# A change to a kernel

A Trainium2 kernel in raw Bass. Each change is traced through the code before it is run; then its result is given, and at the end why.

## The inputs

From the reference program:

~~~python
kernel_name = 'mk_adaln_d1_jaxref_r2_5b31fd'
~~~

The reference program's inputs, by name, type and shape:

~~~text
L0_attn_x: float32 [4, 2048, 512]
L0_attn_Wq: float32 [512, 512]
L0_attn_bq: float32 [512]
L0_attn_Wk: float32 [512, 512]
L0_attn_bk: float32 [512]
L0_attn_Wv: float32 [512, 512]
L0_attn_bv: float32 [512]
L0_attn_Wo: float32 [512, 512]
L0_attn_bo: float32 [512]
L0_ffn_w_gate: float32 [1408, 512]
L0_ffn_w_up: float32 [1408, 512]
L0_ffn_w_down: float32 [512, 1408]
L0_c: float32 [4, 512]
L0_wmod: float32 [512, 3072]
~~~

## The kernel

This version passes the check below. Parts that the changes do not touch are left out, as marked.

~~~python
from contextlib import ExitStack
import concourse.bass as bass
from concourse import mybir
ALU = mybir.AluOpType
ACT = mybir.ActivationFunctionType
AX = mybir.AxisListType
F32 = mybir.dt.float32
F16 = mybir.dt.float16
I32 = mybir.dt.int32
U32 = mybir.dt.uint32
P = 128
B, L, D = 4, 2048, 512
# ... lines 13 to 342 left out
                    pe.wait_ge(wmod_loaded[k], 16)
                for c in range(KC):
                    for k in range(2):
                        last = pe.matmul(mm[k][32 * k:32 * k + B, :], con["c_silu"][:, c, :], wmod[:, c, k * D:(k + 1) * D],
                                         start=c == 0, stop=c == KC - 1)
                last.then_inc(mod_ready, 1)
                pe.wait_ge(consts_ready, 1)
                turn(0, range(0, 2))
                pe.wait_ge(mod_done, 2)
                for s in range(2):
                    lanes = slice(32 * s, 32 * s + B)
                    for c in range(KC):
                        last = pe.transpose((pst, nps)[s][:, c * B:(c + 1) * B], mods[lanes, c * P:(c + 1) * P], con["ident"][lanes, lanes])
                last.then_inc(modT_ready, 1)
                turn(0, range(2, KC))
                pe.wait_ge(proj_lo, 1)
                for n in range(BLOCKS):
                    if n == 0:
                        query(0, 0)
                        turn(1, range(0, 2))
                        query(0, 1)
                        turn(1, range(2, KC))
                    else:
                        if n + 1 < BLOCKS:
                            turn(n + 1, range(0, 2))
                        query(n, 0)
                        if n + 1 < BLOCKS:
                            turn(n + 1, range(2, KC))
                        query(n, 1)
                    if n >= 2:
                        turn_norms(n - 2)
                    query(n, 2)
                    query(n, 3)
                for n in (BLOCKS - 2, BLOCKS - 1):
                    turn_norms(n)
def queries_of(t):
    return min(P, NQ - t * P)
def fetch_queries(pool, scratch, con, early, h):
    q_rows = scratch["q"].rearrange("b l (h r) -> (b l h) r", r=HD)
    u = h % 2
    need(pool, early["q_cut"], h - 1)
    for t in range(QT):
        n = queries_of(t)
        pool.indirect_dma_start(early["q_sel"][u][0:n, t, :], None, q_rows,
                                bass.IndirectOffsetOnAxis(ap=con["chosen"][0:n, t, h:h + 1], axis=0))\
            .then_inc(early["q_in"][u], 16)
def cut_queries(pool, early, h):
    u = h % 2
    sel, split = early["q_sel"][u], early["q_split"][u]
    pool.wait_ge(early["q_in"][u], (h // 2 + 1) * 16 * QT)
    need(pool, early["q_turned"], h - 1)
    pool.tensor_copy(split[:, :, 0:2 * HD].rearrange("p t (k r) -> p t k r", k=2),
                     sel[:, :, :].unsqueeze(2).to_broadcast([P, QT, 2, HD])).then_inc(early["q_high"], 1)
    pool.wait_ge(early["q_high"], h + 1)
    pool.tensor_tensor(split[:, :, 2 * HD:3 * HD], sel[:, :, :], split[:, :, 0:HD], ALU.subtract).then_inc(early["q_cut"], 1)
def bridge_views(early):
    k_max = [t[0:KROWS, 0:L // 2].bitcast(F16) for t in early["bridge"]]
    k_exp = [t[0:KROWS + 2, L // 2:L].bitcast(F16) for t in early["bridge"]]
    v_tok = [t[:, L:L + TILES * VCOLS].rearrange("p (t r) -> p t r", r=VCOLS) for t in early["bridge"]]
    return k_max, k_exp, v_tok
def keys_values(nc, keep, io, scratch, con, proj, h_hi, h_lo, early, ahead):
    BLOCKS = B * L // N
    PER_B = L // N
    ORDER = [BLOCKS - 2, BLOCKS - 1] + list(range(BLOCKS - 2))
    GROUPS = 2 * KC
    BITS = 31
    W = L // 2
    LOW = 32
    LOW_BITS = 5
    HIGH = -(-NQ // LOW)
    PARTS = 8
    QH = BH // PARTS
    SLOTS = HIGH * LOW
    CHOOSE = GROUPS + 4
    MODS = GROUPS
    RANK = 5 * GROUPS + 4
    MARK = 6 * GROUPS + 5
    SUM_AT = {MARK + 2 * p + 3 - p % 2: p for p in range(PARTS)}
    LIST = MARK + 25
    WARM = 11 * GROUPS + 4
# ... lines 423 to 429 stand in the diff
    LOAD_IN = {{3: 2, ONE_BANK: 11, ONE_BANK + 1: 14}.get(k, HALF_OF[k - 2] + 1): k for k in range(2, UNITS)}
    STEPS_AT = {}
    for k, half in HALF_OF.items():
        for step in range(8):
            STEPS_AT.setdefault(half * KC - KC + step if k in SLOW else half * KC + step // 2, []).append((k, step))
    with ExitStack() as stack:
        m = Memory(nc, stack)
        k32 = m.sb("k32", [P, KC, N], F32)
        k_hi = m.sb("k_hi", [P, KC, N], F16)
        k_lo = m.sb("k_lo", [P, KC, N], F16)
        v32 = m.sb("v32", [P, H, TB, VCOLS], F32)
        zeros = m.sb("zeros", [P, D], F32)
        spare = m.sb("t_spare", [P, 3 * W], F32)
        bv = early["bv"]
        bk = m.sb("bk", [P, KC], F32)
        mods = m.sb("mods2", [P, D], F32)
        sgn = m.sb("sgn", [P, D], F32)
        mag = m.sb("mag", [P, D], F32)
        raw = m.sb("raw", [P, D], F32)
        work = early["bridge"]
        f_src = [m.sb("f_src", [P, FF], F32), spare[:, 0:FF], m.sb("t_r", [P, W], F32)]
        f_amax, f_scale, f_inv = (m.sb(f"f_{k}", [P, FF // BLK], F32) for k in ("amax", "scale", "inv"))
        f_mg = m.sb("f_magic", [P, FF], F32)
        f_quant = m.sb("f_quant", [P, FF], F32)
        f_rows = [m.sb(f"f_row_{k}", [P, FF], F16) for k in ("hi", "lo")]
        f_hi, f_lo = ([m.sb(f"f_{k}", [P, FC, P], F16),
                       spare[:, FF + at:FF + at + FF // 2].bitcast(F16).rearrange("p (c n) -> p c n", n=P)]
                      for k, at in (("hi", 0), ("lo", FF // 2)))
        nrm, a, e = (spare[:, k * W:(k + 1) * W] for k in range(3))
        r = f_src[2]
        ones = m.sb("t_ones", [P, W], F32)
        pair = m.sb("t_pair", [P, P], F16)
        shift = m.sb("t_shift", [P, P], F32)
        best = m.sb("t_best", [P, 1], I32)
        trial = m.sb("t_trial", [P, 1], I32)
        count = m.sb("t_count", [P, 1], F16)
        enough = m.sb("t_enough", [P, 1], I32)
        left = m.sb("t_left", [P, 1], F32)
        slotT = m.sb("l_slotT", [P, TILES, BH], F32)
        high_i = m.sb("l_high_i", [P, TILES, BH], I32)
        low_i = m.sb("l_low_i", [P, TILES, BH], I32)
        high = m.sb("l_high", [P, PARTS, TILES, QH], F16)
        low = m.sb("l_low", [P, PARTS, TILES, QH], F16)
        row_i = m.sb("l_row_i", [P, TILES, QH], I32)
        row = m.sb("l_row", [P, TILES, QH], F16)
        base_i = m.sb("l_base_i", [P, BH], I32)
        base = m.sb("l_base", [P, BH], F32)
        row_at = [m.sb(f"l_row_at{u}", [P, TILES, HIGH, QH], F16) for u in range(2)]
        low_at = [w[:, :].bitcast(F16).rearrange("p (c q t h) -> p c q t h", c=LOW, q=2, t=TILES) for w in work]
        k_max, k_exp, v_tok = bridge_views(early)
        top4 = m.sb("top4", [P, QT - 1, 4], F32)
        exp_try = m.sb("exp_try", [P, 1], F32)
        blocks_of = m.sb("l_blocks", [HIGH * QH, PARTS, QH, LOW], F16)
        lists = m.sb("l_lists", [BH, SLOTS], F16)
        mm = [m.ps(f"mm{k}", [P, D]) for k in range(4)]
        c_ps = m.ps("c_ps", [P, N])
        g_ps = [m.ps(f"g_ps{k}", [P, N]) for k in range(2)]
        bias_loaded, ones_set, zeros_set = keep.sem("bias_loaded"), keep.sem("ones_set"), keep.sem("zeros_set")
        h_in = keep.sems("h_in", 2)
        k_ready, v_ready, k_done, v_done = keep.sem("k_ready"), keep.sem("v_ready"), keep.sem("k_done"), keep.sem("v_done")
        khi_done, klo_done, k_stored, v_stored = (keep.sem("khi_done"), keep.sem("klo_done"), keep.sem("k_stored"),
                                                  keep.sem("v_stored"))
        wmod_in, mod2_ready, mod2_step, mod2_done, mod_stored = (
            keep.sems("wmod_in", 2), keep.sem("mod2_ready"), keep.sem("mod2_step"), keep.sem("mod2_done"), keep.sem("mod_stored"))
        f_loaded, f_step, f_read, f_done = keep.sems("f_loaded", 2), keep.sem("f_step"), keep.sem("f_read"), keep.sem("f_done")
        f_turned, fhi_done, flo_done, f_stored = (keep.sem("f_turned"), keep.sem("fhi_done"), keep.sem("flo_done"),
                                                  keep.sems("f_stored", 2))
        nrm_loaded, pairs_set = keep.sem("nrm_loaded"), keep.sem("pairs_set")
        tried, counted, summed_up, settled = keep.sem("tried"), keep.sem("counted"), keep.sem("summed_up"), keep.sem("settled")
        pick_step, offset_ready, slot_done, slot_turned = (keep.sem("pick_step"), keep.sem("offset_ready"),
                                                           keep.sem("slot_done"), keep.sem("slot_turned"))
        rows_set, list_step, marked, high_set = keep.sem("l_rows_set"), keep.sem("l_step"), keep.sem("l_marked"), keep.sem("l_high_set")
        summed, taken, list_moved, list_in, list_turned = (keep.sem("l_summed"), keep.sem("l_taken"), keep.sem("l_moved"),
                                                           keep.sem("l_in"), keep.sem("l_turned"))
        warm_taken, warm_copied, warm_scored, warm_max = (keep.sem("warm_taken"), keep.sem("warm_copied"), keep.sem("warm_scored"),
                                                          keep.sem("warm_max"))
        warm_gathered, warm_top, warm_rows, ones_of_k = (keep.sem("warm_gathered"), keep.sem("warm_top"), keep.sem("warm_rows"),
                                                         keep.sem("ones_of_k"))
        (wk_hi, wk_lo), (wv_hi, wv_lo) = proj[1:3]
        o_blocks = scratch["o"].rearrange("b (j t p) d -> (b j) p t d", t=TB, p=P)
# ... lines 510 to 534 left out
        def unit_at(s, g):
            return UNIT_IN.get((s * GROUPS + g) // KC)
        def last_unit(s, g):
            return UNIT_IN.get((s * GROUPS + g) // KC - 1)
        def turned_unit(s, g):
            return UNIT_IN.get((s * GROUPS + g) // KC - 2)
        with nc.Block() as block:
            @block.sync
            def _(sp):
# ... lines 544 to 561 left out
                def store_unit(i):
                    u = buffer_of(i)
                    sp.wait_ge(f_turned, 32 * (i + 1))
                    for part, t in ((0, f_hi[u]), (1, f_lo[u])):
                        if is_down(i):
                            sp.dma_start(scratch["dn"][part].rearrange("p c (r n) -> r p c n", n=P)[i - GATE_UNITS],
                                         t[:, :, :]).then_inc(f_stored[u], 16)
                        else:
                            for w in range(2):
                                sp.dma_start(scratch["gu"][part, w].rearrange("p c (r n) -> r p c n", n=P)[i],
                                             t[:, w * KC:(w + 1) * KC, :]).then_inc(f_stored[u], 16)
                def next_unit(s, g):
                    i = LOAD_IN.get((s * GROUPS + g) // KC)
                    if i is not None:
                        load_unit(i)
                def done_unit(s, g):
                    if turned_unit(s, g) is not None:
                        store_unit(turned_unit(s, g))
                    if last_unit(s, g) is not None:
                        turn_unit(last_unit(s, g))
                def store_keys(s):
                    b, j = divmod(ORDER[s], PER_B)
                    sp.wait_ge(klo_done, s + 1)
                    for part, t in ((0, k_hi), (1, k_lo)):
                        sp.dma_start(scratch["k"][part, b].rearrange("(c p) l -> p c l", p=P)[:, :, j * N:(j + 1) * N],
                                     t[:, :, :]).then_inc(k_stored, 16)
                def store_values(s):
                    b, j = divmod(ORDER[s], PER_B)
                    sp.wait_ge(v_done, s * TB + 2 * TB)
                    sp.dma_start(scratch["v"][b].rearrange("h p t r -> p h t r")[:, :, j * TB:(j + 1) * TB, :],
                                 v32[:, :, :, :]).then_inc(v_stored, 16)
                def load_h(s):
                    sp.wait_ge(v_ready, (s - 1) * TB)
                    for part, t in ((0, h_hi[s % 2]), (1, h_lo[s % 2])):
                        sp.dma_start(t[:, :, :], scratch["h"][part, ORDER[s]]).then_inc(h_in[s % 2], 16)
                load_unit(0)
                sp.dma_start(bk[:, :], io["bk"]).then_inc(bias_loaded, 16)
                sp.dma_start(bv[:, :], io["bv"].unsqueeze(0).to_broadcast([P, D])).then_inc(bias_loaded, 16)
                for k in range(2):
                    sp.dma_start(nrm[k * BH:(k + 1) * BH, :], scratch["nrm"].rearrange("b h l -> (b h) l")[:, k * W:(k + 1) * W])\
                      .then_inc(nrm_loaded, 16)
                load_unit(1)
                for k in range(2):
                    at = 2 * (k + 1) * D
                    sp.dma_start(work[k][:, :].rearrange("p (k n) -> p k n", k=KC),
                                 io["wmod"].rearrange("(k p) n -> p k n", p=P)[:, :, at:at + 2 * D]).then_inc(wmod_in[k], 16)
                sp.wait_ge(zeros_set, 1)
                def load_key_rows(tiles, sems, h):
                    for k, part in enumerate((0, 1, 0)):
                        sp.dma_start(tiles[h][k * HD:(k + 1) * HD, :], scratch["k"][part, 0, h * HD:(h + 1) * HD, :]).then_inc(sems[h], 16)
                for s in range(BLOCKS):
                    next_unit(s, 0)
                    if 1 <= s < BLOCKS - 1:
                        load_h(s + 1)
                    if s == 11:
                        sp.wait_ge(k_stored, 32 * s)
                        load_key_rows(k_max, early["km_in"], 0)
                    if s == 13:
                        load_key_rows(k_exp, early["ke_in"], 0)
                    if s == 14:
                        load_key_rows(k_max, early["km_in"], 1)
                    if s == 14:
                        sp.wait_ge(v_stored, 16 * (s - 1))
                        sp.dma_start(v_tok[0][:, :, :], scratch["v"][0, 0]).then_inc(early["v_in"][0], 16)
                    if s >= 1:
                        store_values(s - 1)
                    next_unit(s, KC)
                    if 1 <= s < 1 + PER_B:
                        sp.dma_start(o_blocks[s - 1], zeros[:, :].unsqueeze(1).to_broadcast([P, TB, D]))\
                          .then_inc(con["o_zeroed"], 16)
                    if s * GROUPS < max(SUM_AT) <= (s + 1) * GROUPS:
                        sp.wait_ge(taken, PARTS)
                        for h in range(QH):
                            sp.dma_start(list_blocks[h], blocks_of[h:HIGH * QH:QH, :, h, :]).then_inc(list_moved, 16)
                        sp.wait_ge(list_moved, 16 * QH)
                        sp.dma_start(lists[:, :], scratch["list"]).then_inc(list_in, 16)
                    done_unit(s, 0)
                    store_keys(s)
                    if s == 3:
                        sp.wait_ge(mod2_done, 4)
                        for n in range(4):
                            sp.dma_start(scratch["mod"][:, 2 + n, :], mods[32 * n:32 * n + B, :]).then_inc(mod_stored, 16)
                    done_unit(s, KC)
                store_unit(UNITS - 1)
                store_values(BLOCKS - 1)
                sp.wait_ge(k_stored, 32 * BLOCKS)
                sp.wait_ge(v_stored, 16 * BLOCKS)
                sp.wait_ge(mod_stored, 16 * 4)
                for u in range(2):
                    sp.wait_ge(f_stored[u], 16 * stores_through(max(k for k in range(UNITS) if buffer_of(k) == u)))
            @block.gpsimd
            def _(pool):
                pool.iota(row_i[:, :, :], pattern=[[P, TILES], [0, QH]], base=0, channel_multiplier=1).then_inc(rows_set, 1)
                for b in range(B):
                    pool.iota(base_i[:, b * H:(b + 1) * H], pattern=[[1, H]], base=b * L * H, channel_multiplier=0)\
                        .then_inc(rows_set, 1)
                def scale_unit(i):
                    n = columns(i)
                    pool.wait_ge(f_read, i + 1)
                    pool.tensor_tensor(blocks(f_quant[:, 0:n]), blocks(f_quant[:, 0:n]), per_block(f_scale[:, 0:n // BLK], n // BLK),
                                       ALU.mult).then_inc(f_done, 1)
                for u in range(2):
                    pool.memset(early["q_sel"][u][:, :, :], 0.0).then_inc(early["q_zero"], 1)
                for s in range(BLOCKS):
                    if unit_at(s, 0) is not None:
                        scale_unit(unit_at(s, 0))
                    if s == 10:
                        pool.wait_ge(early["q_zero"], 2)
                        pool.wait_ge(early["listed"], 2)
                    if 10 <= s < 13:
                        fetch_queries(pool, scratch, con, early, s - 10)
                    pool.wait_ge(khi_done, s + 1)
                    pool.tensor_tensor(k_lo[:, :, :], k32[:, :, :], k_hi[:, :, :], ALU.subtract).then_inc(klo_done, 1)
                    if unit_at(s, KC) is not None:
                        scale_unit(unit_at(s, KC))
                    if 10 <= s < 13:
                        cut_queries(pool, early, s - 10)
            @block.vector
            def _(ve):
                def quantise(i, step):
                    n = columns(i)
                    nb = n // BLK
                    src, mg = source_of(i)[:, 0:n], f_mg[:, 0:n]
                    amax, scale, inv = f_amax[:, 0:nb], f_scale[:, 0:nb], f_inv[:, 0:nb]
                    if step == 0:
                        ve.wait_ge(f_loaded[i % 2], 16 * loads_through(i))
                    else:
                        ve.wait_ge(f_step, i * F_STEPS + step)
                    if step == 0:
                        ve.tensor_reduce(amax, blocks(src), AX.X, ALU.max, apply_absolute_value=True).then_inc(f_step, 1)
                    elif step == 1:
                        need(ve, f_done, i)
                        ve.tensor_scalar(scale, amax, 1.0 / 6.0, 1e-12, ALU.mult, ALU.max).then_inc(f_step, 1)
                    elif step == 2:
                        ve.reciprocal(inv, scale).then_inc(f_step, 1)
                    elif step == 3:
                        ve.scalar_tensor_tensor(out=blocks(src), in0=blocks(src), scalar=TIE_DOWN,
                                                in1=per_block(inv, nb), op0=ALU.mult, op1=ALU.mult).then_inc(f_step, 1)
                    elif step == 4:
                        ve.tensor_scalar(mg.bitcast(I32), src.bitcast(I32), EXP_BITS, None, ALU.bitwise_and).then_inc(f_step, 1)
                    elif step == 5:
                        ve.tensor_scalar(mg, mg, 1.0, ROUND, ALU.max, ALU.mult).then_inc(f_step, 1)
                    elif step == 6:
                        ve.tensor_tensor(src, src, mg, ALU.add).then_inc(f_step, 1)
                    else:
                        need(ve, flo_done, i)
                        ve.tensor_tensor(f_quant[:, 0:n], src, mg, ALU.subtract).then_inc(f_read, 1)
                def low_of_unit(i):
                    n = columns(i)
                    ve.wait_ge(fhi_done, i + 1)
                    ve.scalar_tensor_tensor(out=f_rows[1][:, 0:n], in0=f_quant[:, 0:n], scalar=F_UP, in1=f_rows[0][:, 0:n],
                                            op0=ALU.mult, op1=ALU.subtract).then_inc(flo_done, 1)
                def take_mod(n):
                    if n == 0:
                        ve.wait_ge(mod2_ready, 1)
                    lanes = slice(32 * n, 32 * n + B)
                    src, out = g_ps[0][lanes, :], mods[lanes, :]
                    if n == 1:
                        ve.tensor_copy(out, src).then_inc(mod2_done, 1)
                    elif n == 2:
                        ve.tensor_scalar(out, src, 1.0, None, ALU.add).then_inc(mod2_done, 1)
                    else:
                        at = 4 * (n // 3)
                        ve.tensor_scalar(sgn[lanes, :], src, 0.0, 0.5, ALU.is_ge, ALU.subtract).then_inc(mod2_step, 1)
                        ve.tensor_copy(raw[lanes, :], src).then_inc(mod2_step, 1)
                        ve.wait_ge(mod2_step, at + 2)
                        ve.scalar_tensor_tensor(out=mag[lanes, :], in0=raw[lanes, :], scalar=-1.0, in1=raw[lanes, :],
# ... lines 729 to 1062 left out
def attend(nc, keep, scratch, con, ffn, early, ahead, shared, banks, then):
# ... lines 1064 to 1078 left out
    with ExitStack() as stack:
# ... lines 1080 to 1126 left out
        with nc.Block() as block:
            @block.sync
            def _(sp):
                f_front, f_run = then["sync"](sp, o_divided, o_stored)
                def load_k_max(h, u):
                    need(sp, max_ready, h * CH - CH)
                    for k, part in enumerate((0, 1, 0)):
                        sp.dma_start(k_max[u][k * HD:(k + 1) * HD, :], k_d[part][h]).then_inc(km_in[u], 16)
                def load_k_exp(h, u):
                    need(sp, s_ready, h * STEPS - STEPS)
                    for k, part in enumerate((0, 1, 0)):
# ... lines 1138 to 1456 left out
def feed_forward(nc, keep, io, scratch, con, proj, ffn, early, shared, banks):
# ... lines 1458 to 1824 left out
    def tensor(pe, divided):
# ... lines 1826 to 1867 left out
        def down(t):
            need(pe, z_done, t)
            for k, (c0, n) in enumerate(T2_CHUNKS):
# ... lines 1871 to 2003 left out
~~~

## The check

Each version is built for the chip and then run in the instruction-level simulator with its race detector on. The run must end, and the outputs must be finite and agree with the reference within bounds. A version can fail by a data race, a semaphore race, a deadlock, NaN or inf, wrong values, a read of memory that it has not written, or a refusal by the build. The simulator fills memory that was never written with NaN and refuses most reads of bytes that still belong to an earlier tile.

## Change 1, to the kernel above

~~~diff
--- before.py
+++ after.py
@@ -423,7 +423,7 @@
     GATE_UNITS = FF // P
     UNITS = GATE_UNITS + B
     F_STEPS = 7
-    UNIT_IN = {h: k for k, h in enumerate((0, 1, 4, 6, 8, 10, 18, 19, 21, 22, 24, 25, 27, 28, 30))}
+    UNIT_IN = {h: k for k, h in enumerate((0, 1, 4, 6, 8, 10, 17, 18, 20, 21, 23, 24, 26, 27, 29))}
     HALF_OF = {k: h for h, k in UNIT_IN.items()}
     ONE_BANK = 6
     SLOW = range(2, ONE_BANK)
~~~

### Trace

1. Inventory. The single hunk alters `UNIT_IN`: units 0 to 5 keep halves 0, 1, 4, 6, 8, 10; units 6 to 14 move from 18, 19, 21, 22, 24, 25, 27, 28, 30 to 17, 18, 20, 21, 23, 24, 26, 27, 29. Derived from it are `HALF_OF`, `LOAD_IN`, `STEPS_AT`, `unit_at`, `last_unit` and `turned_unit`. Touched through them are the `f_*` buffers, `spare`, `scratch["gu"]`, `scratch["dn"]`, and, among the semaphores, `f_loaded`, `f_step`, `f_read`, `f_done`, `fhi_done`, `flo_done`, `f_turned`, `f_stored`. No tile, shape or bank changes.

2. Sizes. `B, L, D = 4, 2048, 512`; `mm` is `[P, D]`, and `UNITS = GATE_UNITS + B` is 15 by the length of the list, so `FF` is 1408 and `GATE_UNITS` 11. KC is 4 (512/128), `GROUPS` 8. Sixteen blocks fit the passing list: its last half, 30, lies in s = 15, giving halves 0 to 31.

3. Does `LOAD_IN` lose a unit through a key collision? New keys: unit 2 at 1, unit 3 at 2, 4 at 5, 5 at 7, 6 at 11, 7 at 14, 8 at 18, 9 at 19, 10 at 21, 11 at 22, 12 at 24, 13 at 25, 14 at 27. All are distinct, and every load comes before its unit's half. Unit 6 is loaded at half 11 and worked at 17; unit 7 at 14 and 18. No load is dropped.

4. Does the earlier unit 6 meet the list sums? `MARK` is 53, `SUM_AT` ends at group 69, and unit 6's steps sit at groups 68 to 71. On SP in s = 8, `sp.wait_ge(taken, PARTS)` is passed before `done_unit(8, ...)`; `last_unit` there asks for halves 15 and 16, both empty. Unit 6 is turned at half 18 (s = 9) and stored at half 19. The printed lines give no cycle. The vector body that interleaves the two is left out.

5. Could Pool hang in s = 10? Its order becomes `scale_unit(8)`, wait `listed` 2, fetch 0, `k_lo`, `scale_unit(9)`, cut 0. `scale_unit(8)` waits `f_read` 9, produced at groups 80 to 83; unit 9 waits `f_read` 10, groups 84 to 87. Both lie before `WARM` = 92. In s = 11 unit 10 (groups 92 to 95) precedes cut 1, while cut 0 is already done. The printed lines show no cycle; ScalarE's part is left out.

6. Middle trip of the SP stages. Unit 8 at half 20: turned at half 21 by `done_unit(10, KC)`, stored at half 22 by `done_unit(11, 0)`. The consecutive pairs keep their spacing, so each stage still runs once here.

7. Last trip. Formerly unit 14 at half 30 was turned at half 31, and its store would have been at half 32, outside the loop; `store_unit(UNITS - 1)` after the loop supplied it. Now unit 14 is at half 29: turned at half 30, `done_unit(15, 0)`. At half 31, `done_unit(15, KC)` evaluates `UNIT_IN.get(31 - 2)` = 14, so `store_unit(14)` runs inside the loop. Then `last_unit` asks for half 30, which is empty, and the loop ends.

8. Does the closing call then store unit 14 twice? Nothing guards it: `store_unit(UNITS - 1)` follows directly. Unit 14 is presumably a down unit (index 3 of 4), so each call issues two DMAs to `scratch["dn"][part]...[3]`, giving four DMAs over two destinations.

9. Does a wait order the two writes of each destination? The only wait in `store_unit` is `sp.wait_ge(f_turned, 32 * (i + 1))`, 480, already satisfied at the first call. No `f_stored` wait stands between the calls. The Trainium skill's DMA page says two DMAs through the same engine or queue are not ordered for their writes; only the completion semaphore orders them. So the second write to the same DRAM bytes is unordered with the first, though the bytes are equal.

10. Does the ending repair it? `sp.wait_ge(f_stored[u], 16 * stores_through(...))` presumably counts each unit once (its body is left out), while 32 extra increments arrive on `f_stored[u]`. The wait can then be met by a mixture of first and second stores. The second store may also still be writing when the block ends, against later readers of `dn`. That is a further, semaphore-side fault, met after the duplicate write.

11. Weighing. The load schedule and the printed order of the middle trips hold. The duplicate store of unit 14 is certain on every schedule and comes before the ambiguous final wait. Values would be the same either way, so wrong numbers are unlikely. The forecast is a data race on `scratch["dn"]`, with a semaphore race on `f_stored` as the runner-up.

Verdict before the run: it fails with a data race (chance of passing: 8 in 100).

### Result

The version failed with a data race.

~~~text
RaceCondition: Single-core race (core 0)
WRITE(dn_d) without proper synchronization with prior op WRITE(dn_d) that updates f_stored0 to 624, but this WRITE only waited on f_stored0 >= 608. Both are SDMA packets (numbered per (queue, engine) ring, over the whole run, in the order their producers registered them): prior is packets on HWDGE queue of SP (qSPDynamicHW) engines 0,1,2,3,4,5,6,7,8,9,10,11,12,13,14,15 (#298 on engine 0); current is packets on HWDGE queue of SP (qSPDynamicHW) engines 0,1,2,3,4,5,6,7,8,9,10,11,12,13,14,15 (#300 on engine 0): same ring (engine 0), but no packet from #298 up to (not including) #300 carries DMB or [cut]
Prior Instruction I-2947 :  SP DMACopy wait:S[f_turned]>=480 out=[dt.float16@dn_d_set+384:[[512, 1408], [1, 1], [1, 128]]] in=[dt.float16@f_hi_set:[[1408, 128], [128, 11], [1, 128]]] queue=qSPDynamicHW mode=Copy oob_is_err=True cce_op=AluOpType.bypass single_packet=False ant_dge_precooked=False  update:S[f_stored0]+=16
Current Instruction I-2950 :  SP DMACopy wait:S[f_turned]>=480 out=[dt.float16@dn_d_set+384:[[512, 1408], [1, 1], [1, 128]]] in=[dt.float16@f_hi_set:[[1408, 128], [128, 11], [1, 128]]] queue=qSPDynamicHW mode=Copy oob_is_err=True cce_op=AluOpType.bypass single_packet=False ant_dge_precooked=False  update:S[f_stored0]+=16
~~~

## Trying a fix

Steps 7 to 9 found it: I-2947 and I-2950 are part 0 of unit 14, sent by the loop and by `store_unit(UNITS - 1)`; `+384` is row block 3. A simple repair leaves one store. The loop now supplies it, so the closing call goes; `store_values(BLOCKS - 1)` remains single.

~~~diff
--- before.py
+++ after.py
@@ -643,5 +643,4 @@
                             sp.dma_start(scratch["mod"][:, 2 + n, :], mods[32 * n:32 * n + B, :]).then_inc(mod_stored, 16)
                     done_unit(s, KC)
-                store_unit(UNITS - 1)
                 store_values(BLOCKS - 1)
                 sp.wait_ge(k_stored, 32 * BLOCKS)
~~~

Unit 14 is still turned at half 30 and stored at half 31, now once, so both parts have a single write and `f_stored0` gets no extra 32. The final wait likely counts each unit once and then covers exactly that store. The remaining risk is a second fault from the shifted units in the left-out vector and scalar bodies; since the run reached the last store before the report, that weighs little. Chance of passing: 90 in 100.

The patched version passed the check.

The run confirms that one store of unit 14 suffices in the simulator (the patched version was not run on a chip). The patch cures the fault and gives up nothing of the change. Two wordings need correcting: "`+384` is row block 3" is a block of 128 columns, index 3 of `r` in `p c (r n)`; "the last store" is the last unit store, since `store_values(BLOCKS - 1)` follows. The try rested on the left-out vector and scalar bodies and, for the final wait, on the left-out body of `stores_through`.

## Why change 1 failed

By the DMA page of the Trainium skill, a later write on the same queue is not ordered after an earlier one; the completion semaphore orders them. Before the change, unit 14's loop store fell at half 32, past the last trip, so the closing call was its only store.

Harm on a chip is unclear: both writes carry the same bytes, but if `stores_through`, whose body is left out, counts each unit once, the final wait could pass with a store unfinished.

The trace in hindsight. The first forecast, a data race on `scratch["dn"]`, was right, and steps 7, 8 and 9 decided it. The message settles step 8's "presumably a down unit", since the write goes to `dn_d_set`. Step 10 rested on the left-out body of `stores_through`; its surplus of 32 increments follows from the printed code, but the semaphore race that step 11 named as runner-up was not reported. The patched version has no such surplus. Steps 4 and 5 left vector and ScalarE lines open; the patched version keeps the new halves and ran to its end without a hang.

To carry over. When a schedule table for a software-pipelined loop is shifted earlier, recheck the drain calls after the loop: a stage that used to fall past the last trip may now run inside it, and the drain then repeats its DMA writes with no completion wait between.
